# A change to a kernel

A Trainium2 kernel in raw Bass. Each change is traced through the code before it is run; then its result is given, and at the end why.

## The inputs

The reference program's inputs, by name, type and shape:

~~~text
L0_attn_x: float32 [8, 256, 128]
L0_attn_Wq: float32 [128, 128]
L0_attn_bq: float32 [128]
L0_attn_Wk: float32 [128, 128]
L0_attn_bk: float32 [128]
L0_attn_Wv: float32 [128, 128]
L0_attn_bv: float32 [128]
L0_attn_Wo: float32 [128, 128]
L0_attn_bo: float32 [128]
L0_ffn_wg: float32 [64, 128]
L0_ffn_shared_w1: float32 [768, 128]
L0_ffn_shared_w2: float32 [128, 384]
L0_ffn_expert_w1: float32 [64, 768, 128]
L0_ffn_expert_w2: float32 [64, 128, 384]
L1_attn_Wq: float32 [4, 128, 128]
L1_attn_bq: float32 [4, 128]
L1_attn_Wk: float32 [4, 128, 128]
L1_attn_bk: float32 [4, 128]
L1_attn_Wv: float32 [4, 128, 128]
L1_attn_bv: float32 [4, 128]
L1_attn_Wo: float32 [4, 128, 128]
L1_attn_bo: float32 [4, 128]
L1_attn_W1: float32 [4, 128, 512]
L1_attn_b1: float32 [4, 512]
L1_attn_W2: float32 [4, 512, 128]
L1_attn_b2: float32 [4, 128]
L1_attn_ln1_s: float32 [4, 128]
L1_attn_ln1_b: float32 [4, 128]
L1_attn_ln2_s: float32 [4, 128]
L1_attn_ln2_b: float32 [4, 128]
L1_attn_lnf_s: float32 [128]
L1_attn_lnf_b: float32 [128]
L1_ffn_w_router: float32 [128]
L1_ffn_w_block: float32 [128, 128]
~~~

## The kernel

This version passes the check below. Parts that the changes do not touch are left out, as marked.

~~~python
from contextlib import ExitStack
import numpy as np
import concourse.bass as bass
from concourse import mybir
ALU = mybir.AluOpType
ACT = mybir.ActivationFunctionType
AX = mybir.AxisListType
F32 = mybir.dt.float32
F16 = mybir.dt.float16
I32 = mybir.dt.int32
U32 = mybir.dt.uint32
P = 128
# ... lines 13 to 16 left out
GT = 4
GROUP = GT * P
GROUPS = TOK // GROUP
HEADS, DH = 16, 8
NE, TOPK, CAP, FFN = 64, 8, 160, 384
# ... lines 22 to 26 left out
LAYERS, FF = 4, 512
# ... lines 28 to 30 left out
EPS_LN, EPS_ATTN = 1e-5, 1e-6
# ... lines 32 to 70 left out
class Chain:
    def __init__(self, eng, sem):
        self.eng, self.sem, self.n, self.off = eng, sem, 0, 0
    def did(self, ins):
        ins.then_inc(self.sem, 1)
        self.n += 1
        return self.off + self.n
    def after(self, number):
        self.eng.wait_ge(self.sem, number)
    def loop(self, i, per):
        self.n0, self.per = self.n, per
        self.off = i * per
    def end_loop(self, times):
        assert self.n - self.n0 == self.per, (self.n - self.n0, self.per)
        self.n = self.n0 + times * self.per
        self.off = 0
def program(nc, cst, xt0, xr0, l0w, l0p, l0r, bo0, l0s, ew, l1w, l1p, l1r, fin_r, mod_w, out):
    with ExitStack() as ctx:
        def sb(name, shape, dt=F32):
            return ctx.enter_context(nc.sbuf_tensor(name, [P] + shape, dt))
        sems = {}
        def sem(name):
            if name not in sems:
                sems[name] = ctx.enter_context(nc.semaphore(name))
            return sems[name]
# ... lines 96 to 98 left out
        C = sb("consts", [C_ALL])
        ident = C[:, C_ID:C_ID + P]
        tri16, ones16 = sb("tri16", [P], F16), sb("ones16", [P], F16)
        x1 = sb("x1", [TILES, D])
        x1t = sb("x1t", [TOK])
        shared = sb("shared", [TILES, D])
        logits = sb("logits", [TILES, NE])
        gates = sb("gates", [TILES, NE])
        ring = sb("ring", [RING, 9 * D])
        arena = sb("arena", [ARENA])
        def carve(parts, at=0):
            made = {}
            for name, shape, dt in parts:
                n = int(np.prod(shape))
                words = n if dt != F16 else n // 2
                a = arena[:, at:at + words]
                if dt != F32:
                    a = a.bitcast(dt)
                if len(shape) == 2:
                    a = a.rearrange("p (a b) -> p a b", b=shape[1])
                elif len(shape) == 3:
                    a = a.rearrange("p (a b c) -> p a b c", b=shape[1], c=shape[2])
                made[name] = a
                at += words
            assert at <= ARENA, at
            return made
        PRODS = 8
        A = carve([("xt", (TOK,), F32), ("w", (4 * P,), F32), ("z", (2, GT, 2 * D), F32), ("kp", (2, GT, D), F32),
                   ("ek", (GT, D), F32), ("q", (2, GROUP), F32), ("eq", (GROUP,), F32), ("rq", (GROUP,), F32),
                   ("kvp", (2, GT, DH * D), F32), ("prod", (4, GROUP), F32), ("kvm", (2, D), F32),
                   ("wide", (GT, D), F32), ("inv", (GROUP,), F32), ("ant", (GROUP,), F32), ("xs", (GT, D), F32)])
        xr = shared
        l0ps = sb("l0ps", [1])
        kv_bias = sb("kv_bias", [2 * D])
        bo_bc = sb("bo_bc", [D])
        sw = sb("sw", [NE + 9 * D])
        small = sb("small", [1024])
        den = small[:, 0:2 * 64].rearrange("p (u n) -> p u n", u=2)
        rden = small[:, 128:128 + 2 * 64].rearrange("p (u n) -> p u n", u=2)
        low_bits = small[:, 256:512].bitcast(I32)
        replaced = small[:, 768:1024].rearrange("p (i e) -> p i e", e=NE)
        NORMS = {"first": (0, 0), "combine": (0, GROUPS), "final": (0, 2 * GROUPS),
                 "norm1": (1, 0), "second": (1, GROUPS * LAYERS), "norm2": (2, 0), "last": (2, GROUPS * LAYERS)}
        SHIFTS = {"first": ("shift_first_then_combine", 0), "combine": ("shift_first_then_combine", GROUPS - 1),
                  "norm1": ("shift_norm1_then_second", -1), "second": ("shift_norm1_then_second", GROUPS - 1),
                  "norm2": ("shift_late_norm2", 2 - GROUPS * LAYERS), "last": ("shift_last", 0),
# ... lines 145 to 154 stand in the diff
        place16 = sb("place16", [TILES * NE], F16)
        new_token = sb("new_token", [GT * NE], F16)
        a_code, b_code = sb("a_code", [RA * EG], F16), sb("b_code", [RB * NE], F16)
        token16 = hidden[:, 3 * FB - 1].bitcast(F16)
        carry = sb("carry", [2, NE], F16)
        index_parts = sb("index_parts", [2, 4, RB])
        route = small[:, 512:768]
        best8 = sb("best8", [TILES, 8])
        slots = sb("slots", [NEG, 2, RB])
        picked = sb("picked", [4, 2 * RB, EG])
        gather_all, scatter_all = sb("gather_all", [NEG, RB], U32), sb("scatter_all", [NEG, RB], U32)
        slot_gate = sb("slot_gate", [NEG, RB])
        picked_gate = sb("picked_gate", [RB, EG])
        TE = TILES * NE
        R = carve([("a", (NEG, TILES, RA * EG), F16), ("b", (2 * RB, TE), F16), ("mask", (TE,), F16)])
        at_mask = (RA * TE + 2 * RB * TE) // 2
        ai16, bi16 = zeros[:, 0:TE // 2].bitcast(F16), zeros[:, TE // 2:TE].bitcast(F16)
        QUAD, HALF = P // 4, P // 2
        Z = 2 * D // QUAD * (QUAD + 1)
        KV = HALF + HEADS // 2
        LW, LP = 12 * P, 9
        at_relu = ARENA - (2 * FFB * GROUP + 2 * TOPK * D)
        B = carve([("h", (GROUPS, GT, D), F32), ("ht", (GROUPS, GROUP), F32), ("q", (GROUPS, GROUP), F32),
                   ("z", (GROUPS, GT * Z), F32), ("kp", (GROUPS, GT, D), F32), ("eq", (2, GROUP), F32),
                   ("ek", (2, GT, D), F32), ("kvm", (GROUPS, 2 * KV), F32)])
        B.update(carve([("relu", (2, FFB, GROUP), F32)], at_relu))
        SOON = 2
        late = [B["kp"][:, m] for m in range(GROUPS)] + [B["eq"][:, m] for m in range(2)]
        late = [(a if len(a.shape) == 2 else a.rearrange("p i d -> p (i d)")) for a in late]
        layer_cols = sb("layer_cols", [LAYERS, LP])
        bq_up = sb("bq_up", [LAYERS])
        den1, rden1 = sb("den1", [2, GT, HEADS]), sb("rden1", [2, GT, HEADS])
        GOT, BACK = 8, 3
        got_at = [arena[:, at_mask:at_mask + RB * ROUTED], logits[:].rearrange("p i e -> p (i e)")[:, 0:RB * ROUTED],
                  gates[:].rearrange("p i e -> p (i e)")[:, 0:RB * ROUTED], small[:, 0:RB * ROUTED]]
        got_at += [arena[:, TILES * RA * EG // 2 * q:TILES * RA * EG // 2 * q + RB * ROUTED] for q in range(GOT - 4)]
        got = [a.rearrange("p (b c) -> p b c", c=ROUTED) for a in got_at]
        E = {"back": x1t[:, 0:BACK * RB * D].rearrange("p (u b c) -> p u b c", u=BACK, b=RB)}
        flat_hidden = hidden[:].rearrange("p a n -> p (a n)")
        at = 0
        for name, shape in (("xt", (2, EG, RB * RA)), ("yt", (2, RB, P)), ("silu", (2, FB * CAP)), ("prod", (2, FB * CAP))):
            n = int(np.prod(shape))
            E[name] = flat_hidden[:, at:at + n].rearrange("p (u n) -> p u n", u=2)
            if len(shape) == 3:
                E[name] = E[name].rearrange("p u (a b) -> p u a b", a=shape[1])
            at += n
        assert at <= 3 * FB * GROUP
        def own_bank(g):
            return 7 if g else 1
        block = ctx.enter_context(nc.Block())
        def tiles(buf, g):
            return buf[:, GT * g:GT * (g + 1)]
        def cols(buf, g):
            return buf[:, bass.ds(g * GROUP, GROUP)]
        def bank3(b, n=P):
            return bank[b][:, 0:GT * n].rearrange("p (i n) -> p i n", n=n)
        def norm_stats(v, ch, kind, n, g, src, shifted=False):
            s = 2 * NORMS[kind][0] + g % 2
            for i in range(GT):
# ... lines 214 to 231 stand in the diff
            s = 2 * which + g % 2
            pool.wait_ge(sem(f"rstd{which}_ready"), before + n + 1)
            pool.tensor_tensor(shift[:, s, :], neg_mean[:, s, :], rstd[:, s, :], ALU.mult).then_inc(
                sem(SHIFTS[kind][0]), 1)
        def norm_apply_scalar(act, kind, n, g, src, dst, done):
            s = 2 * NORMS[kind][0] + g % 2
            act.wait_ge(sem(SHIFTS[kind][0]), SHIFTS[kind][1] + n + 1)
            for i in range(GT):
                ins = act.activation(dst[:, i, :], src[:, i, :], ACT.Identity, bias=shift[:, s, i:i + 1],
                                     scale=rstd[:, s, i:i + 1])
            ins.then_inc(sem(done), 1)
        def norm_apply(v, kind, n, g, src, dst, done):
            which, before = NORMS[kind]
            s = 2 * which + g % 2
            v.wait_ge(sem(f"rstd{which}_ready"), before + n + 1)
            for i in range(GT):
                ins = v.tensor_scalar(dst[:, i, :], src[:, i, :], mv[:, s, i, 0:1], rstd[:, s, i:i + 1],
                                      ALU.subtract, ALU.mult)
            ins.then_inc(sem(done), 1)
        LAG = 2
        FIRST, REST = range(0, 3), range(3, RB)
        def tiles_at(buf, g):
            return buf[:, bass.ds(g * GT, GT), :]
        flat_ring = ring[:].rearrange("p j n -> p (j n)")
        w_qkv, w_o = flat_ring[:, 0:3 * P], flat_ring[:, 3 * P:4 * P]
        w_up, w_down = flat_ring[:, 4 * P:8 * P], flat_ring[:, 8 * P:12 * P]
        at = LW
        lrows = flat_ring[:, at:at + 4 * LAYERS * D].rearrange("p (l n) -> p l n", l=LAYERS)
        at += 4 * LAYERS * D
        mod_sb, fin_rows = flat_ring[:, at:at + 2 * D], flat_ring[:, at + 2 * D:at + 4 * D]
        at += 4 * D
        scores = flat_ring[:, at:at + 2 * GROUP].rearrange("p (s n) -> p s n", s=2)
        at += 2 * GROUP
        at_spare = at
# ... lines 266 to 285 left out
        ITEMS = GROUPS * LAYERS
        def pipeline(eng, fill, slot, tail, body=None):
            fill()
            with eng.Fori(1, LAYERS) as l:
                if body:
                    body(l)
                for j in range(GROUPS):
                    slot(l * GROUPS + (j - 1), GROUPS - 1 + j, l)
            if body:
                body(None)
            slot(ITEMS - 1, ITEMS - 1, 1)
            tail()
# ... lines 298 to 345 left out
        def _(sp):
# ... lines 347 to 389 left out
            with sp.Fori(1, LAYERS) as l:
# ... lines 391 to 404 left out
        def _(pe):
# ... lines 406 to 774 left out
            def attend(n, k, g):
# ... lines 776 to 778 left out
                pe.sem_inc(sem("steps"))
# ... lines 780 to 862 left out
            def sum_processed(g):
                if g >= 2:
                    pe.wait_ge(sem(f"var{NORMS['last'][0]}_ready"), NORMS["last"][1] + g - 1)
# ... lines 866 to 878 left out
            def slot(t, k, l):
# ... lines 880 to 889 left out
            def tail():
# ... lines 891 to 893 left out
                down(last - 2, last - 2, g - 2, LAYERS - 1)
                turn_attention(last, last, g)
                turn_norm2(last - 1, last - 1, g - 1)
                output(last, last, g, LAYERS - 1)
                up(last - 1, last - 1, g - 1, LAYERS - 1)
                down(last - 1, last - 1, g - 1, LAYERS - 1)
# ... lines 900 to 902 left out
                up(last, last, g, LAYERS - 1)
                own_scores(0)
                down(last, last, g, LAYERS - 1)
# ... lines 906 to 925 left out
            def fill():
# ... lines 927 to 953 left out
            pipeline(pe, fill, slot, tail)
        @block.scalar
        def _(act):
# ... lines 957 to 985 left out
            def exp_gates(g):
# ... lines 987 to 989 left out
                for i in range(GT * g, GT * g + GT):
                    ins = act.activation(gates[:, i, :], logits[:, i, :], ACT.Exp, bias=minus_top[:, i:i + 1])
                ins.then_inc(sem("gates_exp"), 1)
            def scale_gates(g):
                act.wait_ge(sem("inv_sum_ready"), g + 1)
                act.wait_ge(sem("gates_exp"), g + 1)
                for i in range(GT * g, GT * g + GT):
                    ins = act.activation(gates[:, i, :], gates[:, i, :], ACT.Copy, scale=inv_sum[:, i:i + 1])
                ins.then_inc(sem("gates_ready"), 1)
# ... lines 999 to 1012 left out
            for made, at, n in ((tri16, C_TRI, P), (ones16, C_ONES, P), (a_code, C_A, RA * EG)):
                ins = act.activation(made[:], C[:, at:at + n], ACT.Copy)
            ins.then_inc(sem("codes_ready"), 1)
# ... lines 1016 to 1076 left out
            def norm1_columns(n, g, l):
                act.wait_ge(sem("turned1"), n + 1)
                act.sem_inc(sem("steps"))
                act.activation(B["ht"][:, g], bank[0][:], ACT.Identity, bias=layer_col(l, 2),
                               scale=layer_col(l, 1)).then_inc(sem("ht_ready"), 1)
            def exp_q(n, k, g, l):
# ... lines 1083 to 1085 left out
                act.sem_inc(sem("steps"))
# ... lines 1087 to 1099 left out
            def center_first():
                norm_apply_scalar(act, "final", 0, 0, tiles(state, 0), B["h"][:, 0], "centered")
            def norm2_columns(n, g, l):
                act.wait_ge(sem("turned3"), n + 1)
                act.sem_inc(sem("steps"))
                act.activation(B["ht"][:, g], bank[0][:], ACT.Identity, bias=layer_col(l, 4),
                               scale=layer_col(l, 3)).then_inc(sem("h2t_ready"), 1)
            def relus(n, g, l, which=range(FFB)):
                for f in which:
                    act.wait_ge(sem("up_mm"), FFB * n + f + 1)
                    act.sem_inc(sem("steps"))
# ... lines 1111 to 1131 left out
            def slot(t, k, l):
# ... lines 1133 to 1144 left out
            def tail():
# ... lines 1146 to 1149 left out
                norm2_columns(last - 1, g - 1, LAYERS - 1)
                relus(last - 1, g - 1, LAYERS - 1)
# ... lines 1152 to 1154 left out
                norm2_columns(last, g, LAYERS - 1)
                keep_scores(0)
                relus(last, g, LAYERS - 1)
# ... lines 1158 to 1174 left out
                keep_scores(3)
                keep_own(3)
                gelu(3)
                twice(3)
                for f in range(GROUPS):
                    norm_apply_scalar(act, "last", f, f, B["kp"][:, f], B["h"][:, f], "out_ready")
            def begin_x(g):
                norm_apply_scalar(act, "combine", g, g, B["h"][:, g], tiles(x2, g), "x2_ready")
            def apply_norm1(g):
                norm_apply_scalar(act, "norm1", g, g, tiles(state, g), B["h"][:, g], "h1_ready")
            def fill():
                act.activation(B["ek"][:, 0, 0, 0:1], minus_one[:], ACT.Exp)
                norm1_columns(0, 0, 0)
                exp_q(0, 0, 0, 0)
                begin_x(1)
                exp_k(0, 0, 0)
                apply_norm1(1)
                attention_columns(0, 0)
                norm1_columns(1, 1, 0)
                begin_x(2)
                exp_q(1, 1, 1, 0)
                exp_k(1, 1, 1)
                norm2_columns(0, 0, 0)
                apply_norm1(2)
                relus(0, 0, 0, (0, 1))
                begin_x(3)
                relus(0, 0, 0, (2, 3))
                attention_columns(1, 1)
                norm1_columns(2, 2, 0)
                exp_q(2, 2, 2, 0)
                exp_k(2, 2, 2)
                apply_norm1(3)
            act.wait_ge(sem("cols_in"), 16)
            pipeline(act, fill, slot, tail)
        @block.gpsimd
        def _(pool):
# ... lines 1211 to 1218 stand in the diff
            pool.indirect_dma_start(bo_bc[:], None, bo0[:, :],
                                    bass.IndirectOffsetOnAxis(ap=zeros[:, 0:1].bitcast(U32), axis=0)).then_inc(
                sem("bo_in"), 16)
            def key_values(g, odd, which):
                for t in which:
                    pool.tensor_tensor(*key_value_parts(g, odd, t), ALU.mult).then_inc(sem("kvp_ready"), 1)
            def add_bias(g):
                if g == 0:
                    pool.wait_ge(sem("xr_then_fin_in"), 16)
                    pool.wait_ge(sem("bo_in"), 16)
                pool.tensor_tensor(tiles(xr, g), tiles(xr, g), bo_bc[:].unsqueeze(1).to_broadcast([P, GT, D]),
                                   ALU.add).then_inc(sem("xr_ready"), 1)
            pool.wait_ge(sem("kp0_ready"), 1)
            key_values(0, 0, range(GT - BY_V))
            key_values(0, 1, range(GT))
            for g in range(GROUPS):
                if g:
                    norm_rstd(pool, "first", g - 1, g - 1)
                    norm_shift(pool, "first", g - 1, g - 1)
                add_bias(g)
                if g + 1 < GROUPS:
                    pool.wait_ge(sem("kp0_ready"), g + 2)
                    if g >= 1:
                        pool.wait_ge(sem("cum_mm"), CUMS * g)
                    for odd in range(2):
                        key_values(g + 1, odd, range(GT))
            norm_rstd(pool, "first", GROUPS - 1, GROUPS - 1)
            norm_shift(pool, "first", GROUPS - 1, GROUPS - 1)
            def gather_block(Q, b):
                if b == 0:
                    if Q % 2 == 0:
                        pool.wait_ge(sem("indices_ready"), call_of(Q) + 1)
                    if Q >= GOT:
                        pool.wait_ge(sem("slot_gate_ready"), Q - GOT + 1)
                pool.indirect_dma_start(got[Q % GOT][:, b, :], None, dispatch_dram[:, :],
# ... lines 1254 to 1285 left out
            def add_bo(n, g, l):
                pool.wait_ge(sem("h1_ready"), n + 1)
                pool.sem_inc(sem("steps"))
                pool.tensor_tensor(tiles(plus, g), tiles(state, g), row_of(l, 2), ALU.add).then_inc(sem("plus_bo"), 1)
            def add_b2(n, g, l):
                pool.wait_ge(sem("mid_ready"), n + 1)
                pool.sem_inc(sem("steps"))
                pool.tensor_tensor(tiles(plus, g), tiles(state, g), row_of(l, 3), ALU.add).then_inc(sem("plus_b2"), 1)
            def scale_shift_early(kind, g):
                norm_rstd(pool, kind, g, g)
                norm_shift(pool, kind, g, g)
            def fill():
# ... lines 1298 to 1313 left out
            def slot(t, k, l):
# ... lines 1315 to 1317 left out
                norm_rstd(pool, "norm2", t - 2, g - 2)
                if item(k, -1):
                    norm_rstd(pool, "norm1", t + 1, g + 1)
                if k == ITEMS - 1:
                    norm_rstd(pool, "final", 0, 0)
                    norm_shift(pool, "final", 0, 0)
                    add_last_bias(3)
            def add_last_bias(g):
                pool.wait_ge(sem("xr_then_fin_in"), 32)
                pool.wait_ge(sem("x_ready"), g + 1)
                pool.tensor_tensor(tiles(x2, g), tiles(x2, g), fin_rows[:, D:2 * D].unsqueeze(1).to_broadcast([P, GT, D]),
                                   ALU.add).then_inc(sem("plus_lnf"), 1)
            def scale_shift(kind, done, f):
                if f >= 2:
                    pool.wait_ge(sem(done), f - 1)
                norm_rstd(pool, kind, f, f)
                norm_shift(pool, kind, f, f)
            def tail():
                last, g = ITEMS - 1, GROUPS - 1
                norm_rstd(pool, "norm2", last - 1, g - 1)
                norm_shift(pool, "norm2", last - 1, g - 1)
                add_b2(last - 1, g - 1, LAYERS - 1)
                scale_shift("second", "x3_ready", 0)
                norm_rstd(pool, "norm2", last, g)
                norm_shift(pool, "norm2", last, g)
                add_b2(last, g, LAYERS - 1)
                norm_rstd(pool, "final", 1, 1)
                scale_shift("second", "x3_ready", 1)
                norm_rstd(pool, "final", 2, 2)
                scale_shift("second", "x3_ready", 2)
                norm_rstd(pool, "final", 3, 3)
                scale_shift("second", "x3_ready", 3)
                scale_shift("last", "out_ready", 0)
                scale_shift("last", "out_ready", 1)
                scale_shift("last", "out_ready", 2)
                scale_shift("last", "out_ready", 3)
            pool.wait_ge(sem("rows_in"), 16)
            pipeline(pool, fill, slot, tail)
        @block.vector
        def _(v):
            ch = Chain(v, sem("vector_step"))
            v.wait_ge(sem("l0p_then_mod_in"), 32)
            ch.after(ch.did(v.tensor_scalar(kv_bias[:, 0:D], kv_bias[:, 0:D], 1.0, None, ALU.add)))
            def add_kv_bias(g):
                if g >= 2:
                    v.wait_ge(sem("kvp_ready"), products_done(g - 2, 1))
                    v.wait_ge(sem("state0_mm"), g - 1)
                for h in range(2):
                    v.wait_ge(sem("kv_mm"), 2 * g + h + 1)
                    v.tensor_tensor(A["z"][:, g % 2, 2 * h:2 * h + 2, :],
                                    bank[1 + h][:].rearrange("p (i n) -> p i n", i=2),
                                    kv_bias[:].unsqueeze(1).to_broadcast([P, 2, 2 * D]), ALU.add).then_inc(
                        sem("z0_ready"), 1)
            def query(g):
                v.wait_ge(sem("q_parts"), g + 1)
                if g >= 2:
                    v.wait_ge(sem("sums_mm"), 3 * (g - 1))
                v.scalar_tensor_tensor(A["q"][:, g % 2], A["eq"], 1.0, A["rq"], ALU.min, ALU.add).then_inc(
                    sem("q0_ready"), 1)
            def key(g):
                v.wait_ge(sem("ek0_ready"), g + 1)
                if g >= 2:
                    v.wait_ge(sem("kvp_ready"), products_done(g - 2, 1))
                    v.wait_ge(sem("cum_mm"), CUMS * (g - 2) + 1)
                v.scalar_tensor_tensor(A["kp"][:, g % 2], A["ek"], 1.0, A["z"][:, g % 2, :, 0:D], ALU.min,
                                       ALU.max).then_inc(sem("kp0_ready"), 1)
            def times_query(g, k):
                c = CUMS * g + k
                v.wait_ge(sem("cum_mm"), c + 1)
                v.wait_ge(sem("q0_ready"), g + 1)
                if c >= PRODS:
                    v.wait_ge(sem("sums_mm"), sums_after(c - PRODS))
                v.tensor_tensor(product_of(c), bank[3 + c % 3][:], A["q"][:, g % 2], ALU.mult).then_inc(
                    sem("cum_read"), 1)
            def mask_state(g):
                v.wait_ge(sem("state0_mm"), g + 1)
                v.tensor_tensor(A["kvm"].rearrange("p b (e h) -> p b e h", h=HEADS),
                                bank[1][:, 0:2 * D].rearrange("p (b e h) -> p b e h", b=2, h=HEADS),
                                head.unsqueeze(1).unsqueeze(1).to_broadcast([P, 2, DH, HEADS]), ALU.mult).then_inc(
                    sem("kvm0_ready"), 1)
            def invert_denominators(g):
# ... lines 1399 to 1401 left out
                ch.after(ch.did(v.tensor_scalar(den[:, g % 2], bank[0][:, 0:GT * HEADS], EPS_ATTN, None, ALU.max)))
                v.reciprocal(rden[:, g % 2], den[:, g % 2]).then_inc(sem("rden_ready"), 1)
            def divide_first(g):
# ... lines 1405 to 1408 left out
                v.tensor_tensor(A["ant"], bank[6][:], A["inv"], ALU.mult).then_inc(sem("an_ready"), 1)
            def first_residual(g):
# ... lines 1411 to 1414 left out
                v.tensor_tensor(A["xs"], bank3(7 if g < GROUPS - 1 else 1), tiles(xr, g), ALU.add).then_inc(sem("xs_ready"), 1)
                v.wait_ge(sem("xs_ready"), g + 1)
                norm_stats(v, ch, "first", g, g, A["xs"])
            def best_of(g):
                v.wait_ge(sem("logits_ready"), g + 1)
                for i in range(GT * g, GT * g + GT):
                    k = ch.did(v.max(best8[:, i, :], logits[:, i, :]))
                ch.after(k)
                v.tensor_scalar(minus_top[:, GT * g:GT * g + GT], tiles(best8, g)[:, :, 0], -1.0, None, ALU.mult)
                v.tensor_tensor(tiles(best_exp, g), tiles(best8, g), tiles(best8, g)[:, :, 0:1].to_broadcast([P, GT, TOPK]),
                                ALU.subtract).then_inc(sem("best_ready"), 1)
            def masks_of(g):
                for t in range(GT):
                    k = ch.did(v.match_replace(replaced[:, t, :], best8[:, GT * g + t, :], logits[:, GT * g + t, :], TAKEN))
                ch.after(k)
                v.tensor_scalar(group_of(R["mask"], g), small[:, 768:1024], 0.5 * TAKEN, None, ALU.is_gt).then_inc(
                    sem("masks_ready"), 1)
            def places_of(g):
# ... lines 1433 to 1436 left out
                v.tensor_tensor_scan(group_of(place16, g), new_token[:], mask, 0.0, ALU.mult, ALU.add)
                if g < GROUPS - 1:
                    if g >= 2:
                        v.wait_ge(sem("rank_mm"), g)
                    ch.after(ch.did(v.tensor_reduce(taken, mask.rearrange("p (i e) -> p e i", i=GT), AX.X, ALU.add)))
                    if g:
                        ins = v.tensor_tensor(carry[:, (g + 1) % 2, :], taken, carry[:, g % 2, :], ALU.add)
                    else:
                        ins = v.tensor_copy(carry[:, 1, :], taken)
                    ins.then_inc(sem("carry_ready"), 1)
            def invert_sums(g):
                v.wait_ge(sem("best_exp_ready"), g + 1)
                ch.after(ch.did(v.tensor_reduce(top_sum[:, GT * g:GT * g + GT], tiles(best_exp, g), AX.X, ALU.add)))
                ch.after(ch.did(v.tensor_scalar(top_sum[:, GT * g:GT * g + GT], top_sum[:, GT * g:GT * g + GT],
# ... lines 1451 to 1453 left out
            def split_ranks(g):
# ... lines 1455 to 1458 left out
                v.scalar_tensor_tensor(group_of(logits_i, g), bank[7][:, 0:GT * NE], -float(BIAS), group_of(R["mask"], g),
                                       ALU.add, ALU.mult).then_inc(sem("rank_read"), 1)
                v.wait_ge(sem("rank_read"), g + 1)
                k = ch.did(v.tensor_scalar(low_bits, group_of(logits_i, g), RA - 1, None, ALU.bitwise_and))
                ch.after(k)
                v.tensor_scalar(group_of(logits_i, g), group_of(logits_i, g), 5, None, ALU.arith_shift_right).then_inc(
                    sem("b_index"), 1)
                ch.after(ch.did(v.tensor_copy(group_of(ai16, g), low_bits)))
# ... lines 1467 to 1471 left out
            for t in range(GT - BY_V, GT):
                v.tensor_tensor(*key_value_parts(0, 0, t), ALU.mult).then_inc(sem("kvp_v_ready"), 1)
# ... lines 1474 to 1508 left out
            def shared_product(m):
                v.wait_ge(sem("hidden_read"), m + 1)
                v.tensor_tensor(hidden[:, m, :], bank[hidden_banks(m)[1]][:], hidden[:, m, :], ALU.mult).then_inc(
# ... lines 1512 to 1520 left out
            def low_table(Q, first=0, last=TILES):
                n = last - first
                ins = v.tensor_tensor(a_out[:, Q, first:last],
                                      a_in[:, first:last, EG * Q:EG * Q + EG].unsqueeze(2).to_broadcast([P, n, RA, EG]),
                                      codes_a.unsqueeze(1).to_broadcast([P, n, RA, EG]), ALU.is_equal)
                if last == TILES:
                    ins.then_inc(sem("one_hots_ready"), 1)
            def high_tables(first, last, low=0, high=TILES):
# ... lines 1529 to 1532 left out
                ch.after(ch.did(v.tensor_tensor(hit, b_in[:, ts, es].unsqueeze(1).to_broadcast(wide),
                                                codes_b[:, :, es].unsqueeze(2).to_broadcast(wide), ALU.is_equal)))
                ch.after(ch.did(v.tensor_tensor(b_out[:, RB:2 * RB, ts, es], hit,
                                                place[:, ts, es].unsqueeze(1).to_broadcast(wide), ALU.mult)))
                ch.after(ch.did(v.tensor_tensor(hit, hit, token[:, ts, es].unsqueeze(1).to_broadcast(wide), ALU.mult)))
            def indices(call):
# ... lines 1539 to 1541 left out
                v.tensor_tensor(picked[:, 0:n], slot_bank(call)[:, 0:2 * RB * EG * n].rearrange(
                    "p (u b e) -> p u b e", u=n, e=EG), own.unsqueeze(1).unsqueeze(1).to_broadcast([P, n, 2 * RB, EG]),
                    ALU.mult).then_inc(sem("slots_read"), 1)
                v.wait_ge(sem("slots_read"), call + 1)
                ch.after(ch.did(v.tensor_reduce(slots[:, qs].rearrange("p g t b -> p g (t b)"), picked[:, 0:n], AX.X,
                                                ALU.add)))
                tok1, place1 = slots[:, qs, 0, :], slots[:, qs, 1, :]
                t8, pad = (index_parts[:, h, 0:n] for h in range(2))
                v.tensor_scalar(gather_all[:, qs], tok1, -1.0, 0.0, ALU.add, ALU.max)
                v.scalar_tensor_tensor(t8, tok1, float(TOPK), place1, ALU.mult, ALU.add)
                ch.after(ch.did(v.tensor_scalar(pad, tok1, 0.0, float(SKIP + TOPK + 1), ALU.is_equal, ALU.mult)))
                v.scalar_tensor_tensor(scatter_all[:, qs], t8, -float(TOPK + 1), pad, ALU.add, ALU.add).then_inc(
# ... lines 1554 to 1594 left out
            def gates_of(Q):
                v.tensor_tensor(picked_gate[:], got[Q % GOT][:, :, D + EG * Q:D + EG * Q + EG],
                                own.unsqueeze(1).to_broadcast([P, RB, EG]), ALU.mult).then_inc(sem("picked_gates"), 1)
                v.wait_ge(sem("picked_gates"), Q + 1)
                v.tensor_reduce(slot_gate[:, Q, :], picked_gate[:], AX.X, ALU.add).then_inc(sem("slot_gate_ready"), 1)
            def product(n):
                v.wait_ge(sem("silu_ready"), n + 1)
                v.tensor_tensor(E["prod"][:, n % 2, :], bank[2 * (n % 2)][:, 0:FB * CAP], E["silu"][:, n % 2, :],
                                ALU.mult).then_inc(sem("prod_g_ready"), 1)
            def rows_back(Q, c):
# ... lines 1605 to 1611 left out
                v.tensor_tensor(E["back"][:, Q % BACK, blocks[0]:blocks[0] + nb, :],
                                bank[6 if c else 7][:, 0:P * nb].rearrange("p (b d) -> p b d", d=D),
                                gate.unsqueeze(2).to_broadcast([P, nb, D]), ALU.mult).then_inc(sem("back_read"), 1)
# ... lines 1615 to 1636 left out
            def add_base(g):
# ... lines 1638 to 1643 left out
                v.tensor_tensor(tiles(shared, g), rows, tiles(x1, g), ALU.add).then_inc(sem("base_ready"), 1)
            def late_product(m):
                v.wait_ge(sem("hidden_read"), m + 1)
                v.tensor_tensor(late[m - FB * SOON], bank[2 * (m % 2)][:], late[m - FB * SOON], ALU.mult).then_inc(
# ... lines 1648 to 1657 left out
            def add_rows(g, first, count):
                rows = spare_rows(g, first, count)
                for width in (4 * D, 2 * D):
                    ch.after(ch.did(v.tensor_tensor(rows[:, :, 0:width], rows[:, :, 0:width],
                                                    rows[:, :, width:2 * width], ALU.add)))
                return ch.did(v.tensor_tensor(H[:, g, first:first + count, :], rows[:, :, 0:D], rows[:, :, D:2 * D], ALU.add))
# ... lines 1664 to 1667 left out
            def add_to_base(g, first, count, rows):
                return ch.did(v.tensor_tensor(H[:, g, first:first + count], rows,
                                              tiles(shared, g)[:, first:first + count], ALU.add))
            def collect_first(k):
                v.wait_ge(sem("base_ready"), 1)
                ch.after(k)
                add_to_base(0, 0, 3, H[:, 0, 0:3])
                v.wait_ge(sem("rows_summed"), 1)
                ch.after(add_to_base(0, 3, 1, bank3(0)[:, 3:4]))
                norm_stats(v, ch, "combine", 0, 0, H[:, 0])
            def collect_second(k):
                v.wait_ge(sem("base_ready"), 2)
                ch.after(k)
                add_to_base(1, 0, 2, H[:, 1, 0:2])
                v.wait_ge(sem("rows_summed"), 3)
                ch.after(add_to_base(1, 2, 2, bank3(6)[:, 2:4]))
# ... lines 1684 to 1692 left out
            def combine_stats(g, k):
                ch.after(k)
                norm_stats(v, ch, "combine", g, g, H[:, g], shifted=True)
            def begin_state(g):
# ... lines 1697 to 1699 left out
                for h in range(2):
                    ins = v.scalar_tensor_tensor(state[:, GT * g + 2 * h:GT * g + 2 * h + 2, :],
                                                 x2[:, GT * g + 2 * h:GT * g + 2 * h + 2, :], root_d, pe_rows,
                                                 ALU.mult, ALU.add)
                ins.then_inc(sem("x_ready"), 1)
            def features(n, g, l):
                for h in range(2):
                    v.wait_ge(sem("kv1_mm"), 2 * n + h + 1)
                    v.tensor_tensor(zrow(g)[:, :, 2 * h:2 * h + 2, :, 0:QUAD],
                                    bank[3 + h][:].rearrange("p (i v b n) -> p v i b n", i=2, v=2, n=QUAD),
                                    lrows[:, bass.ds(l, 1), 0:2 * D].rearrange("p a (v b n) -> p v a b n", v=2, n=QUAD)
                                    .to_broadcast([P, 2, 2, D // QUAD, QUAD]), ALU.add).then_inc(
                        sem("z_ready"), 1)
                v.wait_ge(sem("eq_ready"), n + 1)
                ch.after(ch.did(v.tensor_scalar(B["eq"][:, g % 2], B["eq"][:, g % 2], 1.0, None, ALU.min)))
                v.scalar_tensor_tensor(B["q"][:, g], bank[2][:], bq_up[:, bass.ds(l, 1)], B["eq"][:, g % 2], ALU.add,
# ... lines 1716 to 1720 left out
            def mask_kv(n, g):
# ... lines 1722 to 1724 left out
                v.tensor_tensor(out, kvs[:, :, 0:QUAD].unsqueeze(2).to_broadcast([P, 2, 2, QUAD]),
                                blk.rearrange("p (o n) -> p o n", o=2).unsqueeze(1).to_broadcast([P, 2, 2, QUAD]), ALU.mult)
                v.tensor_tensor(kvm(g)[:, :, HALF:KV],
                                blk.rearrange("p (h d) -> p h d", d=DH)[:, :, 0].unsqueeze(1).to_broadcast([P, 2, HEADS // 2]),
                                kvs[:, :, QUAD:QUAD + 1].to_broadcast([P, 2, HEADS // 2]), ALU.mult).then_inc(
                    sem("kvm_ready"), 1)
            def divide(n, g):
                s = g % 2
                v.wait_ge(sem("num_mm"), n + 1)
                parts = [bank[6 + h][:, 0:GT * KV].rearrange("p (i n) -> p i n", n=KV) for h in range(2)]
                heads = [slice(HEADS // 2 * h, HEADS // 2 * h + HEADS // 2) for h in range(2)]
                for h in range(2):
                    k = ch.did(v.tensor_scalar(den1[:, s, :, heads[h]], parts[h][:, :, HALF:KV], EPS_ATTN, None, ALU.add))
                ch.after(k)
                ch.after(ch.did(v.reciprocal(rden1[:, s], den1[:, s])))
                for h in range(2):
                    ins = v.tensor_tensor(
                        H[:, g, :, HALF * h:HALF * h + HALF].rearrange("p i (h d) -> p i h d", d=DH),
                        parts[h][:, :, 0:HALF].rearrange("p i (h d) -> p i h d", d=DH),
                        rden1[:, s, :, heads[h]].unsqueeze(3).to_broadcast([P, GT, HEADS // 2, DH]), ALU.mult)
                ins.then_inc(sem("an1_ready"), 1)
            def residual1(n, g):
                v.wait_ge(sem("out1_mm"), n + 1)
                v.wait_ge(sem("plus_bo"), n + 1)
                v.tensor_tensor(tiles(state, g), bank3(2), tiles(plus, g), ALU.add).then_inc(sem("mid_ready"), 1)
            def residual2(n, g):
                v.wait_ge(sem("down_mm"), n + 1)
                v.wait_ge(sem("plus_b2"), n + 1)
                v.tensor_tensor(tiles(state, g), bank3(5), tiles(plus, g), ALU.add).then_inc(sem("x_ready"), 1)
            def stats_final(f):
                v.wait_ge(sem("x_ready"), ITEMS + f + 1)
                norm_stats(v, ch, "final", f, f, tiles(state, f), shifted=(f == 0))
            def scale_and_shift_first():
                v.wait_ge(sem("xr_then_fin_in"), 32)
                v.wait_ge(sem("centered"), 1)
                ch.after(ch.did(v.tensor_tensor(H[:, 0], H[:, 0], fin_rows[:, 0:D].unsqueeze(1).to_broadcast([P, GT, D]),
                                                ALU.mult)))
                v.wait_ge(sem("plus_lnf"), 1)
                return ch.did(v.tensor_tensor(H[:, 0], H[:, 0], tiles(x2, 0), ALU.add))
            def scale_final(g):
                b = 2 * NORMS["final"][0] + g % 2
                for t in range(GT):
                    k = ch.did(v.scalar_tensor_tensor(H[:, g, t, :], tiles(state, g)[:, t, :], mv[:, b, t, 0:1],
                                                      fin_rows[:, 0:D], ALU.subtract, ALU.mult))
                return k
            def shift_final(g, scaled):
                b = 2 * NORMS["final"][0] + g % 2
                v.wait_ge(sem("rstd0_ready"), NORMS["final"][1] + g + 1)
                v.wait_ge(sem("plus_lnf"), g + 1)
                ch.after(scaled)
                for t in range(GT):
                    k = ch.did(v.scalar_tensor_tensor(H[:, g, t, :], H[:, g, t, :], rstd[:, b, t:t + 1],
                                                      tiles(x2, g)[:, t, :], ALU.mult, ALU.add))
                return k
            def stats_second(g, shifted):
                if g >= 2:
                    v.wait_ge(sem(SHIFTS["second"][0]), SHIFTS["second"][1] + g - 1)
                ch.after(shifted)
                norm_stats(v, ch, "second", g, g, H[:, g])
            before = C[:, C_BEFORE:C_BEFORE + 2 * SEQ].rearrange("p (h n) -> p h n", h=2)
            junk = B["ek"].rearrange("p s i d -> p (s i d)")
            def choose(g):
                v.wait_ge(sem("own_ready"), g + 1)
                for t in range(GT):
                    i = GT * g + t
                    k = ch.did(v.scalar_tensor_tensor(junk[:, SEQ * t:SEQ * t + SEQ],
                                                      scores[:, g % 2, SEQ * (t // 2):SEQ * (t // 2 + 1)],
                                                      own_s[:, i:i + 1], before[:, t % 2, :], ALU.subtract, ALU.is_gt,
                                                      accum_out=place_s[:, i:i + 1]))
                ch.after(k)
                gs = slice(GT * g, GT * g + GT)
                v.tensor_scalar(chosen_m[:, gs], place_s[:, gs], float(KEEP), None, ALU.is_lt).then_inc(sem("chosen"), 1)
            def blend(g):
                v.wait_ge(sem("processed_ready"), g + 1)
                v.wait_ge(sem("twice_ready"), g + 1)
                v.wait_ge(sem("chosen"), g + 1)
                if g >= 2:
                    v.wait_ge(sem("shift_last"), g - 1)
                gl = bank3(3 + g % 2)
                k = ch.did(v.copy_predicated(B["kp"][:, g], chosen_m[:, GT * g:GT * g + GT].bitcast(U32).unsqueeze(
                    2).to_broadcast([P, GT, D]), gl))
                ch.after(k)
# ... lines 1807 to 1814 left out
            def fill():
# ... lines 1816 to 1849 left out
            def slot(t, k, l):
# ... lines 1851 to 1864 left out
                    apply_norm1(t + 1, (g + 1) % GROUPS)
            def stats_norm2(n, g, shifted=False):
                v.wait_ge(sem("mid_ready"), n + 1)
                norm_stats(v, ch, "norm2", n, g, tiles(state, g), shifted)
            def tail():
                last, g = ITEMS - 1, GROUPS - 1
                mask_kv(last, g)
                stats_norm2(last - 1, g - 1, shifted=True)
                divide(last, g)
                stats_second(0, scale_and_shift_first())
                residual2(last - 2, g - 2)
                residual1(last, g)
                stats_norm2(last, g, shifted=True)
                stats_final(1)
                shifted = shift_final(1, scale_final(1))
                residual2(last - 1, g - 1)
                stats_second(1, shifted)
                stats_final(2)
                shifted = shift_final(2, scale_final(2))
                stats_second(2, shifted)
                residual2(last, g)
                choose(0)
                stats_final(3)
                shifted = shift_final(3, scale_final(3))
                stats_second(3, shifted)
                blend(0)
                for f in range(1, GROUPS):
                    choose(f)
                    blend(f)
            for u in range(BACK):
                v.wait_ge(sem(f"scattered{u}"), 16 * RB * len(range(u, NEG, BACK)))
            for g in range(GROUPS):
                v.memset(zrow(g)[:, 1, :, :, QUAD:], 1.0)
            v.wait_ge(sem("cols_in"), 16)
# ... lines 1899 to 1905 stand in the diff
                else:
                    ch.loop(l - 1, steps)
            pipeline(v, fill, slot, tail, body)
def pack(inputs):
    a = {k: np.asarray(v) for k, v in inputs.items()}
    c = np.ascontiguousarray
    x = a["L0_attn_x"].reshape(TOK, D)
    by_value = lambda m: m.reshape(-1, HEADS, DH).transpose(0, 2, 1).reshape(-1, D)
    wv, bv = by_value(a["L0_attn_Wv"].T), by_value(a["L0_attn_bv"])[0]
    wo = a["L0_attn_Wo"].T.reshape(HEADS, DH, D).transpose(1, 0, 2).reshape(D, D)
    sw2 = a["L0_ffn_shared_w2"].T.reshape(FB, P, D).transpose(1, 0, 2).reshape(P, FB * D)
    w1 = a["L0_ffn_expert_w1"].transpose(0, 2, 1)
    w2 = a["L0_ffn_expert_w2"].transpose(0, 2, 1).reshape(NE, FB, P, D).transpose(0, 2, 1, 3).reshape(NE, P, FB * D)
    lw2 = a["L1_attn_W2"].reshape(LAYERS, FFB, P, D).transpose(0, 2, 1, 3).reshape(LAYERS, P, FFB * D)
    b1 = a["L1_attn_b1"].reshape(LAYERS, FFB, P).transpose(0, 2, 1)
    cols = [a["L1_attn_" + n][:, :, None] for n in ("bq", "ln1_s", "ln1_b", "ln2_s", "ln2_b")]
    return {
        "cst": constants(),
        "xt0": c(x.T),
        "xr0": c(x.reshape(TILES, P, D).transpose(1, 0, 2)),
        "l0w": c(np.concatenate([a["L0_attn_Wq"].T, a["L0_attn_Wk"].T, wv, wo], axis=1)),
        "l0p": c(a["L0_attn_bq"][:, None]),
        "l0r": c(np.concatenate([a["L0_attn_bk"], bv])),
        "bo0": c(a["L0_attn_bo"][None, :]),
        "l0s": c(np.concatenate([a["L0_ffn_wg"].T, a["L0_ffn_shared_w1"].T, sw2], axis=1)),
        "ew": c(np.concatenate([w1, w2], axis=2)),
        "l1w": c(np.concatenate([a["L1_attn_Wq"], a["L1_attn_Wk"], a["L1_attn_Wv"], a["L1_attn_Wo"],
                                 a["L1_attn_W1"], lw2], axis=2)),
        "l1p": c(np.concatenate(cols + [b1], axis=2).transpose(1, 0, 2)),
        "l1r": c(np.stack([a["L1_attn_bk"], a["L1_attn_bv"], a["L1_attn_bo"], a["L1_attn_b2"]], axis=1)),
        "fin_r": c(np.stack([a["L1_attn_lnf_s"], a["L1_attn_lnf_b"]])),
        "mod_w": c(np.concatenate([np.repeat(a["L1_ffn_w_router"][:, None], P, axis=1), a["L1_ffn_w_block"]], axis=1)),
    }
def kernel(**inputs):
# ... lines 1940 to 1943 left out
    aps = [nc.dram_tensor(k, v.shape, mybir.dt.from_np(v.dtype), kind="ExternalInput").ap() for k, v in arrays.items()]
    out = nc.dram_tensor("out", (P, TILES, D), F32, kind="ExternalOutput").ap()
# ... lines 1946 to 1949 left out
~~~

## The check

Each version is built for the chip and then run in the instruction-level simulator with its race detector on. The run must end, and the outputs must be finite and agree with the reference within bounds. A version can fail by a data race, a semaphore race, a deadlock, NaN or inf, wrong values, a read of memory that it has not written, or a refusal by the build. The simulator fills memory that was never written with NaN and refuses most reads of bytes that still belong to an earlier tile.

## Change 1, to the kernel above

~~~diff
--- before.py
+++ after.py
@@ -145,10 +145,8 @@
                   "final": ("shift_final", 0)}
         stats = sb("stats", [6, GT, 6])
         mv = sb("mv", [6, GT, 2])
-        veps = sb("veps", [6, GT])
         rstd = sb("rstd", [6, GT])
         neg_mean, shift = sb("neg_mean", [6, GT]), sb("shift", [6, GT])
-        minus_half = sb("minus_half", [GT])
         minus_one = sb("minus_one", [1])
         zeros = sb("zeros", [1024])
         hidden = sb("hidden", [3 * FB, GROUP])
@@ -214,18 +212,22 @@
                 k = ch.did(v.bn_stats(stats[:, s, i, :], src[:, i, :]))
             ch.after(k)
             v.sem_inc(sem("steps"))
-            for i in range(GT):
-                k = ch.did(v.bn_aggr(mv[:, s, i, :], stats[:, s, i, :]))
-            ch.after(k)
+            var_ready = sem(f"var{NORMS[kind][0]}_ready")
             if shifted or kind in ("first", "second", "last"):
-                v.tensor_scalar(neg_mean[:, s, :], mv[:, s, :, 0], -1.0, None, ALU.mult)
-            v.tensor_scalar(veps[:, s, :], mv[:, s, :, 1], EPS_LN, None, ALU.add).then_inc(
-                sem(f"var{NORMS[kind][0]}_ready"), 1)
+                for i in range(GT):
+                    k = ch.did(v.bn_aggr(mv[:, s, i, :], stats[:, s, i, :]))
+                ch.after(k)
+                v.tensor_scalar(neg_mean[:, s, :], mv[:, s, :, 0], -1.0, None, ALU.mult).then_inc(var_ready, 1)
+            else:
+                for i in range(GT):
+                    ins = v.bn_aggr(mv[:, s, i, :], stats[:, s, i, :])
+                ins.then_inc(var_ready, 1)
         def norm_rstd(pool, kind, n, g):
             which, before = NORMS[kind]
             s = 2 * which + g % 2
             pool.wait_ge(sem(f"var{which}_ready"), before + n + 1)
-            pool.tensor_tensor(rstd[:, s, :], veps[:, s, :], minus_half[:], ALU.pow).then_inc(
+            pool.sem_inc(sem("steps"))
+            pool.tensor_scalar(rstd[:, s, :], mv[:, s, :, 1], EPS_LN, -0.5, ALU.add, ALU.pow).then_inc(
                 sem(f"rstd{which}_ready"), 1)
         def norm_shift(pool, kind, n, g):
             which, before = NORMS[kind]
@@ -1211,8 +1213,7 @@
             pool.memset(zeros[:], 0.0).then_inc(sem("zeros_ready"), 1)
             pool.memset(minus_one[:], -1.0).then_inc(sem("minus_one_ready"), 1)
             pool.memset(new_token[:], 1.0).then_inc(sem("pool_consts"), 1)
-            pool.memset(minus_half[:], -0.5).then_inc(sem("pool_consts"), 1)
-            pool.wait_ge(sem("pool_consts"), 2)
+            pool.wait_ge(sem("pool_consts"), 1)
             pool.memset(new_token[:].rearrange("p (i e) -> p i e", e=NE)[:, :, 0:1], 0.0).then_inc(
                 sem("starts_ready"), 1)
             pool.wait_ge(sem("zeros_ready"), 1)
@@ -1899,7 +1900,7 @@
             v.wait_ge(sem("rows_in"), 16)
             v.tensor_scalar(bq_up[:], layer_cols[:, :, 0], 1.0, None, ALU.add)
             ch.after(ch.did(v.tensor_scalar(lrows[:, :, 0:D], lrows[:, :, 0:D], 1.0, None, ALU.add)))
-            steps = GROUPS * (2 * 2 * GT + 1 + 3)
+            steps = GROUPS * (2 * GT + 1 + 3)
             def body(l):
                 if l is None:
                     ch.end_loop(LAYERS - 1)
~~~

### Trace

1. The hunks in order.
   - Allocations: `veps` ([6, GT]) and `minus_half` ([GT]) go.
   - `norm_stats`: the branch for `shifted` or "first"/"second"/"last" keeps `ch.did` on four `bn_aggr` and puts the `var{w}_ready` increment on the `neg_mean` write. The other branch issues four `bn_aggr` outside the chain; only the last increments `var{w}_ready`.
   - `norm_rstd`: adds `pool.sem_inc(sem("steps"))` and one `pool.tensor_scalar` from `mv[:, s, :, 1]` with add and pow.
   - Pool start: the `minus_half` memset goes, and `pool_consts` is awaited at 1.
   - Vector loop: `steps` becomes `GROUPS * (2 * GT + 1 + 3)`.

2. Removed names. The printed users of `veps` were its write in `norm_stats` and its read in `norm_rstd`, both replaced. `minus_half` had its memset and that read. The removed allocations only free space. `pool_consts` now receives one increment, from `pool.memset(new_token[:], 1.0)`, and the pool awaits 1 before rewriting the first column. The overlap is ordered. Any other wait on `pool_consts` would be in left-out lines.

3. The new pool instruction. Input `mv[:, s, :, 1]` is [P, 4] fp32 in SBUF with a step of two elements; output `rstd[:, s, :]` is [P, 4] in SBUF. PSUM is not touched, so the GpSimd prohibition is not met. It computes (var + 1e-5) ^ -0.5, the earlier value. Pow already ran on this engine through `tensor_tensor`. The immediates need no memory, so the lost `minus_half` wait protects nothing.

4. Does the pool see complete statistics? In the shifted branch, `ch.after(k)` waits for the fourth `bn_aggr`, then `neg_mean` increments `var_ready`. The pool's wait at `before + n + 1` therefore covers both `mv` and `neg_mean`. `norm_shift` waits for `rstd{w}_ready`, which follows that pool read. In the other branch the last of four FIFO VectorE instructions increments the semaphore, and the Trainium skill's PSUM page calls the VectorE queue strict FIFO. An instruction's attached update fires on its completion, and the earlier three precede it in the pipe. Each call still gives exactly one increment, so thresholds such as `NORMS["last"][1] + g - 1` in `sum_processed` are met as before.

5. Can vector overwrite `mv` while the pool reads it? Slot s is reused two groups later. Formerly the pool read `veps[s]`, which vector overwrote in the same `norm_stats` call with only its own chain waits between `bn_aggr` and that write. No wait on another engine lay between the two writes, so whatever ordered the reuse of `veps[s]` against the pool also stands in front of the new `bn_aggr`. In the steady part, `norm_apply` also makes vector wait for `rstd{w}_ready` before proceeding. That closes it for the printed consumers.

6. Who needs `neg_mean`? The pool calls `norm_shift` in the printed tail for "norm2" last-1 and last, and vector calls both `stats_norm2` with `shifted=True`. "final" 0 has `shifted=(f == 0)`. "second" and "last" are in the named kinds. Final 1, 2 and 3 have only `norm_rstd` on pool. The condition itself did not change, so no `neg_mean` write was lost.

7. The loop count. With GT = 4 the old constant was 4 * (16 + 1 + 3) = 80. Per item that is two norms of eight, one minimum in `features`, and three in `divide` (two additions and a reciprocal). Now an unshifted norm gives four chain numbers, so two give 8 = `2 * GT`, and the total is 4 * 12 = 48. The pool slot prints only `norm_rstd` for norm2 and norm1, and vector calls `apply_norm1`, which agrees with unshifted norms there. The assertion in `end_loop` compares against 48; part of the slot is left out, but the printed parts agree.

8. `steps`. The pool increment is added inside `norm_rstd`. Other engines already increment this semaphore, and no printed line waits for it, so no printed wait can be met wrongly by it.

9. Which vector instructions read `mv` after the unchained `bn_aggr`? There are two readers.
   - `norm_apply` first executes `v.wait_ge(sem(f"rstd{which}_ready"), before + n + 1)`. That increment follows the pool's wait on `var_ready`, so all four aggregates are done. Ordered.
   - `scale_final(g)` has no wait of its own. It reads `mv[:, b, t, 0:1]` as a pointer scalar in `scalar_tensor_tensor`.

10. Trace `scale_final(1)` in `tail`: `stats_final(1)` then `shifted = shift_final(1, scale_final(1))`. The argument is evaluated first.
   - `stats_final(1)` waits for `x_ready` at 16 + 1 + 1 = 18 and calls `norm_stats` with kind "final" and `shifted=False`; s = 0 + 1 = 1.
   - It issues four `bn_stats`, then `ch.after(k)` on them, then `bn_aggr` for `mv[:, 1, 0]` to `mv[:, 1, 3]`. The last increments `var0_ready`. No chain wait follows.
   - `scale_final(1)` uses b = 1 and immediately issues t = 0, reading `mv[:, 1, 0, 0:1]`, then t = 1, 2 and 3.
   Before the change, `ch.after(k)` after the aggregates ordered these reads.

11. Could another line close it? `shift_final` waits for `rstd0_ready` at 8 + 1 + 1 = 10 and only then executes `ch.after(scaled)`, but both come after the four reads were issued. The chain numbers from `bn_stats` cover `stats`, not `mv`. `var0_ready` is awaited by the pool, not by vector here.

12. Is queue order enough? The Trainium skill's VectorE page says the drain between instructions does not make a same-engine read-after-write safe, and reports [P,1] scalar operands read stale. It also says one intervening VectorE instruction removed the effect. Here three separate each write from its matching read (write 0 and read 0 have aggregates 1 to 3 between them), so the values may well be right. That observation is no ordering edge, however: no semaphore joins the write of `mv[:, 1, t, 0]` to its read. The race detector judges that, and the kernel chains other such reads, for example after four `v.max` in `best_of`.

13. The same sequence repeats for f = 2 (slot 0) and f = 3 (slot 1). Final 0 takes the shifted branch and its apply runs on ScalarE behind the shift semaphore, so it is sound.

14. Weighing: one fault is found, unordered reads of `mv` in `scale_final(1)`, present on every schedule because no wait exists. Counts and pool reads hold on the printed lines, so neither deadlock nor wrong values is expected earlier. The forecast is a data race on `mv` between `bn_aggr` and `scalar_tensor_tensor` on VectorE, in the tail.

Verdict before the run: it fails with a data race (chance of passing: 8 in 100).

### Result

The version was refused by the build.

~~~text
AssertionError: tensor_scalar on nc.gpsimd: op0=add and op1=pow must each be one of bypass, add, subtract, mult, max, min, is_equal, is_gt, is_ge, is_le, is_lt, the Pool engine's TENSOR_SCALAR op set (neuron-cc: NCC_IXCG966 "Instruction engine check failed (Pool)"; a bit-vector op pair is a Vector-engine-only form there, NCC_IBIR766). not_equal and the bit-vector ops run on nc.vector.tensor_scalar; divide, pow, mod and abs_max on neither engine's tensor_scalar
  line 1947, in kernel: program(nc, *aps, out)
  line 1211, in program: @block.gpsimd
  line 1237, in _: norm_rstd(pool, "first", g - 1, g - 1)
  line 230, in norm_rstd: pool.tensor_scalar(rstd[:, s, :], mv[:, s, :, 1], EPS_LN, -0.5, ALU.add, ALU.pow).then_inc(
~~~

## Trying a fix

The build refuses the new `pool.tensor_scalar` in `norm_rstd`: `ALU.add` is in the printed Pool set, `ALU.pow` is not. Step 3 took its legality from `tensor_tensor`, a different instruction. Line 1237 is only the first call reached. VectorE's `tensor_scalar` has no pow either, so the repair is an add on Pool into `rstd[:, s, :]`, a completion wait, then the former `tensor_tensor` pow, with `minus_half` and its awaited memset restored. Semaphores are limited, so the wait reuses `pool_consts`, whose printed increments all come from Pool, through a `Chain`. Its loop count is 2 * GROUPS = 8: one norm1 and one norm2 per item, likely with none on the left-out slot lines. The same refusal threatens no other printed Pool `tensor_scalar`. The unordered `mv` reads in `scale_final`, found in step 10, are cured too: `var0_ready` at 8 + g + 1 covers all four `bn_aggr`.

~~~diff
--- before.py
+++ after.py
@@ -148,4 +148,5 @@
         rstd = sb("rstd", [6, GT])
         neg_mean, shift = sb("neg_mean", [6, GT]), sb("shift", [6, GT])
+        minus_half = sb("minus_half", [GT])
         minus_one = sb("minus_one", [1])
         zeros = sb("zeros", [1024])
@@ -223,4 +224,5 @@
                     ins = v.bn_aggr(mv[:, s, i, :], stats[:, s, i, :])
                 ins.then_inc(var_ready, 1)
+        pool_ch = Chain(None, sem("pool_consts"))
         def norm_rstd(pool, kind, n, g):
             which, before = NORMS[kind]
@@ -228,5 +230,7 @@
             pool.wait_ge(sem(f"var{which}_ready"), before + n + 1)
             pool.sem_inc(sem("steps"))
-            pool.tensor_scalar(rstd[:, s, :], mv[:, s, :, 1], EPS_LN, -0.5, ALU.add, ALU.pow).then_inc(
+            added = pool_ch.did(pool.tensor_scalar(rstd[:, s, :], mv[:, s, :, 1], EPS_LN, None, ALU.add))
+            pool.wait_ge(pool_ch.sem, added)
+            pool.tensor_tensor(rstd[:, s, :], rstd[:, s, :], minus_half[:], ALU.pow).then_inc(
                 sem(f"rstd{which}_ready"), 1)
         def norm_shift(pool, kind, n, g):
@@ -1213,6 +1217,6 @@
             pool.memset(zeros[:], 0.0).then_inc(sem("zeros_ready"), 1)
             pool.memset(minus_one[:], -1.0).then_inc(sem("minus_one_ready"), 1)
-            pool.memset(new_token[:], 1.0).then_inc(sem("pool_consts"), 1)
-            pool.wait_ge(sem("pool_consts"), 1)
+            pool_ch.did(pool.memset(new_token[:], 1.0))
+            pool.wait_ge(pool_ch.sem, pool_ch.did(pool.memset(minus_half[:], -0.5)))
             pool.memset(new_token[:].rearrange("p (i e) -> p i e", e=NE)[:, :, 0:1], 0.0).then_inc(
                 sem("starts_ready"), 1)
@@ -1354,5 +1358,10 @@
                 scale_shift("last", "out_ready", 3)
             pool.wait_ge(sem("rows_in"), 16)
-            pipeline(pool, fill, slot, tail)
+            def body(l):
+                if l is None:
+                    pool_ch.end_loop(LAYERS - 1)
+                else:
+                    pool_ch.loop(l - 1, 2 * GROUPS)
+            pipeline(pool, fill, slot, tail, body)
         @block.vector
         def _(v):
@@ -1764,4 +1773,5 @@
                 return ch.did(v.tensor_tensor(H[:, 0], H[:, 0], tiles(x2, 0), ALU.add))
             def scale_final(g):
+                v.wait_ge(sem("var0_ready"), NORMS["final"][1] + g + 1)
                 b = 2 * NORMS["final"][0] + g % 2
                 for t in range(GT):
~~~

Both Pool operations are now legal forms, the chain wait orders them, and `rstd{which}_ready` still rises once per norm, after the pow. `scale_final` gains an edge without changing chain numbers, and no semaphore is added. The risks are the Pool loop count of 8, which `end_loop` asserts against left-out slot lines, the vector total of 48, which the failed build never reached, and a left-out use of `pool_consts`. The printed lines support all three. Chance of passing: 77 in 100.

The patched version passed the check.

The run confirms the Pool add followed by the `tensor_tensor` pow, the loop count of 8 and the vector total of 48; the patched version was not run on a chip. For the check, the patch cures the refusal. It gives up the single Pool instruction and the removal of `minus_half`, while vector stays free of the epsilon add. No run tested the `scale_final` wait alone. The loop count rested partly on left-out slot lines.

## Why change 1 failed

The message states the deciding rule: both operations of a Pool `tensor_scalar` must be in that instruction's own set, whatever `tensor_tensor` allows. Before the change, vector added the epsilon with a legal single operation, and Pool took the power through `tensor_tensor` with `minus_half` as its second tensor. That split kept `pow` out of `tensor_scalar`.

On a chip. The build refuses this version, so no program exists and nothing reaches a chip.

The trace in hindsight. Step 3 went wrong. It checked shape, memory and value, then said "Pow already ran on this engine through `tensor_tensor`" and carried that over to `tensor_scalar`, without a check of the operation set. The printed code gave reason to ask: the first kernel allocated `minus_half`, filled it by a memset and used `veps` so that the power ran as a `tensor_tensor`, although scalar immediates would have been shorter. No printed Pool or vector `tensor_scalar` in the first kernel used `pow`.

Step 14 weighed a race, a deadlock and wrong values with no refusal among them, and a refusal precedes any race. The fault that it named, the unordered reads of `mv` in `scale_final`, was never run without a cure, so the results neither confirm nor refute it. The first kernel had `ch.after(k)` after the aggregates there. The patched version adds `v.wait_ge(sem("var0_ready"), NORMS["final"][1] + g + 1)`, which orders them. The counts of 80 and 48 and the waits at 18 and 10 in steps 7, 10 and 11 recount correctly.

To carry over. When a change moves an operation to another instruction form or engine, or fuses operations into one instruction, check each operation against the set allowed for that form on that engine; here, `pow` in a Pool `tensor_tensor` proved nothing about `pow` in a Pool `tensor_scalar`.
